# A change to a kernel

A Trainium2 kernel in raw Bass. Each change is traced through the code before it is run; then its result is given, and at the end why.

## The inputs

From the reference program:

~~~python
kernel_name = 'mk_gnn_preln_d1_gnn_r32_f8d3ec'
~~~

The reference program's inputs, by name, type and shape:

~~~text
x: float32 [50000, 128]
src: int32 [25000]
dst: int32 [25000]
L0_gnn_W1_0: float32 [256, 128]
L0_gnn_b1_0: float32 [128]
L0_gnn_W2_0: float32 [128, 128]
L0_gnn_b2_0: float32 [128]
L0_gnn_ln_g0: float32 [128]
L0_gnn_ln_b0: float32 [128]
L0_gnn_W1_1: float32 [256, 128]
L0_gnn_b1_1: float32 [128]
L0_gnn_W2_1: float32 [128, 128]
L0_gnn_b2_1: float32 [128]
L0_gnn_ln_g1: float32 [128]
L0_gnn_ln_b1: float32 [128]
~~~

## The kernel

This version passes the check below. Parts that the changes do not touch are left out, as marked.

~~~python
from contextlib import ExitStack
import concourse.bass as bass
from concourse import mybir
F32 = mybir.dt.float32
I32 = mybir.dt.int32
ALU = mybir.AluOpType
ACT = mybir.ActivationFunctionType
AX = mybir.AxisListType
P = 128
EPS = 1e-5
SLOPE = 0.01
RING = 4
W = 112
PE_ADDS = 2
LAG = 8
FIRST = -3
EARLY = LAG - 3
class Group:
    def __init__(self, i, c):
        self.i, self.c = i, c
        self.static = isinstance(i, int)
        self.slot, self.half = c % RING, c % 2
        self.active = not self.static or 0 <= c < Group.COUNT
        self.last = self.static and c == Group.COUNT - 1
    def __add__(self, k):
        return Group(self.i, self.c + k)
    def __sub__(self, k):
        return Group(self.i, self.c - k)
    @property
    def n(self):
        return self.c if self.static else self.i * RING + self.c
    @property
    def before(self):
        return min(self.n, Group.COUNT) if self.static else self.n
    @property
    def q(self):
        return self.c // RING if self.static else self.i + self.c // RING
    @property
    def n2(self):
        return self.c // 2 if self.static else self.i * 2 + self.c // 2
def build(nc, x, src, dst, weights, out):
    N, D = x.shape
    E = src.shape[0]
    NODE_TILES = -(-N // P)
    ROW = 2 * P
    PAIRS = -(-E // ROW)
    EDGE_TILES = 2 * PAIRS
    NPAD = -(-N // (4 * P)) * 4 * P
    SUM_TILES = NPAD // P + 1
    GROUPS = NPAD // (4 * P)
    assert GROUPS == PAIRS and GROUPS % 2 == 0
    Group.COUNT = GROUPS
    LAST_STEP = GROUPS + LAG + 5
    LOOP_FROM = LAG + 8
    LOOPS = (GROUPS - 3 - LOOP_FROM) // RING
    LAST_LOADS = N // P - (GROUPS - 1) * 4 + 1
    COLS = 16
    LINES = NODE_TILES // COLS + 1
    STARTS = LINES * COLS
    PB, CB = P.bit_length() - 1, COLS.bit_length() - 1
    AHEAD = 448
    PAD = 98304.0
    LAST = N - P
    h_dram = [nc.dram_tensor(f"h{l}_rows", [NPAD, D], F32, kind="Internal").ap() for l in range(2)]
    sums_dram = nc.dram_tensor("sums_rows", [SUM_TILES * P, D], F32, kind="Internal").ap()
    b_dram = nc.dram_tensor("b_rows", [(PAIRS + 1) * ROW, D + 1], F32, kind="Internal").ap()
    starts_dram = nc.dram_tensor("starts", [STARTS], I32, kind="Internal").ap()
    with ExitStack() as ctx:
        def sb(name, shape, dt=F32):
            return ctx.enter_context(nc.sbuf_tensor(name, shape, dt))
        def sem(name):
            return ctx.enter_context(nc.semaphore(name))
# ... lines 73 to 84 left out
        vec_row = sb("vec_row", [1, 2, 4, D])
        vecs = sb("vecs", [P, 2, 4, D])
        psum = [ctx.enter_context(nc.psum_tensor(f"psum{i}", [P, 4, P], F32)) for i in range(8)]
        blanks_made = sem("blanks_made")
# ... lines 89 to 92 left out
        edges_cast = sem("edges_cast")
        cols_made = sem("cols_made")
        downs_made = sem("downs_made")
        waited = sem("waited")
# ... lines 97 to 121 left out
        b_blank = sb("b_blank", [P, 2, D + 1])
        turned = sem("turned")
        setup_done = sem("setup_done")
        earlier = sb("earlier", [P, P])
# ... lines 126 to 150 left out
        CONSTS = 13
        FLAG = 4
        row_mean = sb("row_mean", [P, 2])
        biases = sb("biases", [P, 2, 2, D])
        PARTS = 3
        KINDS = 4 * PARTS
# ... lines 157 to 170 left out
        MASKS = 11
        NODE_V = [5, 7, 8]
        EDGE_V, EDGE_T = 13, 6
# ... lines 174 to 211 left out
        def per_layer(name):
            return [sem(f"{name}{l}") for l in range(2)]
# ... lines 214 to 234 left out
        def in_slot(slot):
            return (GROUPS - slot + RING - 1) // RING
        def root_active(l, s):
            return not s.static or (-1 if l == 0 else LAG + 3) <= s.n <= GROUPS + LAG + 2
        def root_count(l, s):
            return s.n + 1 - (-1 if l == 0 else LAG + 3)
        def rows_normalised(l, s):
            pair, nodes = l == 0 and (s + 1).active, l == 0 and (s - LAG + 2).active
            return (0 if pair else 2), (6 if nodes else 2)
        def wait_apart(eng, semaphore, value):
            eng.wait_ge(semaphore, value)
            eng.sem_inc(waited, 1)
        def sp_general(sp):
            def node_step(k, base, n):
                table = x if k == 0 else sums_dram
                sp.dma_start(g_rows[:, 0, :], table[bass.ds(base, P), :]).then_inc(node_in[k], 16)
                if k == 2:
                    sp.dma_start(g_x[:, :], x[bass.ds(base, P), :]).then_inc(node_in[k], 16)
                wait_apart(sp, node_vector[k], NODE_V[k] * n + NODE_V[k])
                target = (h_dram[0], h_dram[1], out)[k]
                sp.dma_start(target[bass.ds(base, P), :], g_node[:, 4, :]).then_inc(node_out[k], 16)
                wait_apart(sp, node_out[k], 16 * n + 16)
            sp.wait_ge(setup_done, 3)
            sp.wait_ge(early_done, 4)
            for half in range(2):
                sp.wait_ge(b_out[0][half], 16 * len(range(half, EARLY - 1, 2)))
            for k in range(3):
                if k:
# ... lines 263 to 268 left out
        def pool_general(pool):
            pool.wait_ge(early_done, 4)
            for e in range(EARLY + 3):
                pool.wait_ge(xj_in[0][e % RING], 32 * (e // RING + 1))
            for l in range(2):
# ... lines 274 to 284 left out
        def scalar_general(act):
            act.wait_ge(early_done, 4)
            for k in range(3):
                with act.Fori(0, NODE_TILES) as n:
                    act.wait_ge(node_vector[k], NODE_V[k] * n + 2)
                    nc.scalar.activation(g_root[:, 0:1], g_mean[:, 1:2], ACT.Sqrt,
                                         bias=eps_col[:, 0:1]).then_inc(node_root[k], 1)
        def vector_general(dve):
            dve.wait_ge(early_done, 4)
            def node_steps(k, n, steps):
                def step(ins):
                    steps[0] += 1
                    ins.then_inc(node_vector[k], 1)
                    wait_apart(dve, node_vector[k], NODE_V[k] * n + steps[0])
# ... lines 299 to 308 left out
                step(nc.vector.tensor_scalar(g_node[:, 0, :], g_rows[:, 0, :], g_mean[:, 0:1], g_root[:, 1:2],
                                             ALU.subtract, ALU.mult))
                step(nc.vector.tensor_tensor(g_node[:, 1, :], g_node[:, 0, :], vecs[:, k - 1, 2, :], ALU.mult))
                step(nc.vector.tensor_tensor(g_node[:, 2, :], g_node[:, 1, :], vecs[:, k - 1, 3, :], ALU.add))
                last = g_node[:, 4, :] if k == 1 else g_node[:, 3, :]
                step(nc.vector.scalar_tensor_tensor(last, g_node[:, 2, :], SLOPE, g_node[:, 2, :], ALU.mult, ALU.max))
                if k == 2:
                    step(nc.vector.tensor_tensor(g_node[:, 4, :], g_node[:, 3, :], g_x[:, :], ALU.add))
            def edge_steps(l, t):
                count = [0]
                def step(ins):
                    count[0] += 1
                    ins.then_inc(edge_vector[l], 1)
                    wait_apart(dve, edge_vector[l], EDGE_V * t + count[0])
# ... lines 323 to 335 left out
                dve.wait_ge(edge_tensor[l], EDGE_T * t + 3)
                step(nc.vector.tensor_tensor(g_hid[:, 0, :], psum[2][:, 0, :], vecs[:, l, 0, :], ALU.add))
                step(nc.vector.scalar_tensor_tensor(g_hid[:, 1, :], g_hid[:, 0, :], SLOPE, g_hid[:, 0, :],
                                                    ALU.mult, ALU.max))
                dve.wait_ge(edge_tensor[l], EDGE_T * t + 4)
                step(nc.vector.tensor_copy(g_hidT[:, :], psum[3][:, 0, :]))
                dve.wait_ge(edge_tensor[l], EDGE_T * t + 5)
                step(nc.vector.tensor_tensor(g_msg[:, 0, :], psum[4][:, 0, :], vecs[:, l, 1, :], ALU.add))
                dve.wait_ge(edge_tensor[l], EDGE_T * t + 6)
                step(nc.vector.tensor_tensor(g_msg[:, 1, :], psum[5][:, 0, :], g_rows[:, 2, :], ALU.add))
# ... lines 346 to 358 left out
                    def after(dve_steps):
                        pe.wait_ge(edge_vector[l], EDGE_V * t + dve_steps)
# ... lines 361 to 378 left out
        def need(eng, semaphore, count):
            if not isinstance(count, int) or count > 0:
                eng.wait_ge(semaphore, count)
        def need_apart(eng, semaphore, count):
            if not isinstance(count, int):
                wait_apart(eng, semaphore, count)
            elif count > 0:
                eng.wait_ge(semaphore, count)
        def run_steps(eng, step, first):
            for s in range(first, LOOP_FROM):
                step(Group(0, s))
            with eng.Fori(0, LOOPS) as i:
                for u in range(RING):
                    step(Group(i, LOOP_FROM + u))
            for s in range(LOOP_FROM + RING * LOOPS, LAST_STEP + 1):
                step(Group(0, s))
        def load_nodes(eng, table, to, g, signal):
            if table is x and g.last:
                whole = (N - g.n * 4 * P) // P
                for j in range(whole):
                    eng.dma_start(to[:, g.slot, j, :], x[g.n * 4 * P + j * P:g.n * 4 * P + (j + 1) * P, :]).then_inc(signal[g.slot], 16)
                eng.dma_start(to[0:N % P, g.slot, whole, :], x[N - N % P:N, :]).then_inc(signal[g.slot], 16)
            else:
                eng.dma_start(to[:, g.slot, :, :],
                              table[bass.ds(g.n * (4 * P), 4 * P), :].rearrange("(j p) d -> p j d", p=P)).then_inc(signal[g.slot], 16)
        def store_nodes(eng, l, o):
            if l == 1 and o.last:
                whole = (N - o.n * 4 * P) // P
                eng.dma_start(out[o.n * 4 * P:o.n * 4 * P + whole * P, :].rearrange("(j p) d -> p j d", p=P),
                              w_out[:, o.slot, 0:whole, :]).then_inc(stored[l][o.slot], 16)
                eng.dma_start(out[N - N % P:N, :], w_out[0:N % P, o.slot, whole, :]).then_inc(stored[l][o.slot], 16)
            else:
                eng.dma_start((h_dram[1], out)[l][bass.ds(o.n * (4 * P), 4 * P), :].rearrange("(j p) d -> p j d", p=P),
                              w_out[:, o.slot, :, :]).then_inc(stored[l][o.slot], 16)
        def store_pair(eng, l, e):
            need_apart(eng, b_made[l], e.n + 1)
            eng.dma_start(b_dram[bass.ds(e.n * ROW, ROW), :].rearrange("(k p) d -> p k d", p=P),
                          w_b[:, e.half, :, :]).then_inc(b_out[l][e.half], 16)
        def sp_steps(sp, l):
            nodes = x if l == 0 else h_dram[1]
            starts = [sp.alloc_register(f"start{l}_{j}") for j in range(4)]
            def step(s):
                a = s - LAG
                g = a + 3
                if g.active:
                    need_apart(sp, h_made[l] if l == 0 else x_selected[l], g.n - 3)
                    load_nodes(sp, nodes, w_x, g, x_in[l])
                w = a + 3
                if w.active:
                    sp.load(starts, start_row[0:1, bass.ds(w.n * 4, 4)])
                    need_apart(sp, windows_added[l], w.n - 3)
                    p = w + 2 if not w.static or w.n + 2 < PAIRS else Group(0, PAIRS - 1)
                    need_apart(sp, b_out[l][0], (p.n2 + 1) * 16)
                    need_apart(sp, b_out[l][1], ((p + 1).n2) * 16)
                    for j in range(4):
                        at = sp.snap(starts[j], min_val=0, max_val=E)
                        sp.dma_start(w_win[0:W, w.slot, j, :], b_dram[bass.ds(at, W), :]).then_inc(win_in[l][w.slot], 16)
                e, o = s - 1, a - 6
                if l == 0 and e.active:
                    store_pair(sp, l, e)
                if o.active:
                    need_apart(sp, leaked[l], o.n + 1)
                    store_nodes(sp, l, o)
            return step
        def all_stored(sp, l):
            for slot in range(RING):
                sp.wait_ge(stored[l][slot], 16 * in_slot(slot) + (16 if l == 1 and slot == (GROUPS - 1) % RING else 0))
            for half in range(2):
                sp.wait_ge(b_out[l][half], 16 * (PAIRS // 2))
        def pool_steps(pool, l):
            table = x if l == 0 else h_dram[1][0:N, :]
            b_all = vecs[:, l, 3, :].unsqueeze(1).to_broadcast([P, 4, D])
            def step(s):
                e, e1, a = s + 3, s + 1, s - LAG
                f = a - 3
                if l == 0 and e1.active:
                    need_apart(pool, shift_made[l], root_count(l, s))
                    need_apart(pool, hj_turned[l], e1.n - 1)
                    for k in range(2):
                        last = pool.tensor_scalar(w_hj[:, e1.half, k, :], w_xj[:, e1.slot, k, :], w_inv[:, k:k + 1],
                                                  w_shift[:, k:k + 1], ALU.mult, ALU.add)
                    last.then_inc(hj_made[l], 1)
                if f.active:
                    need_apart(pool, leaked[l] if l == 0 else sloped, f.n - 1)
                    need_apart(pool, scaled[l], f.n + 1)
                    pool.tensor_tensor(w_fin[:, f.half, :, :], w_scaled[:, f.half, :, :], b_all, ALU.add).then_inc(biased[l], 1)
                if e.active:
                    if not e.static or e.n >= RING:
                        need_apart(pool, xj_in[l][e.slot], e.q * 32)
                    pool.tensor_copy(w_idx[:, e.slot, :], src_cols[:, bass.ds(e.n * 2, 2)]).then_inc(index_made[l], 1)
                    need_apart(pool, hj_made[l] if l == 0 else hj_turned[l], e.n - 3)
                    need_apart(pool, index_made[l], e.n + 1)
                    for k in range(2):
                        pool.indirect_dma_start(w_xj[:, e.slot, k, :], None, table,
                                                bass.IndirectOffsetOnAxis(w_idx[:, e.slot, k:k + 1], 0)).then_inc(xj_in[l][e.slot], 16)
# ... lines 474 to 476 left out
            def normalise(n, first):
                for j in range(first, first + 2):
                    last = nc.scalar.activation(w_h[:, n.slot, j, :], w_x[:, n.slot, j, :], ACT.Identity,
                                                bias=w_shift[:, 2 + j:3 + j], scale=w_inv[:, 2 + j:3 + j])
                return last
# ... lines 482 to 494 left out
            def step(s):
                e, a = s, s - LAG
                if l == 1:
                    take_roots(s)
                t, n, g, q, eb = a + 1, a + 2, a - 1, a - 2, s - 1
                if l == 0 and t.active:
                    normalise(t, 2).then_inc(h_made[l], 1)
                if a.active:
                    act.wait_ge(x_selected[l], a.n + 1)
                    need(act, h_summed[l], a.n)
                    nc.scalar.activation(w_xiT[:, :], p_xiT[:, :], selected).then_inc(xiT_copied[l], 1)
                if eb.active:
                    if not eb.static or eb.n >= 2:
                        act.wait_ge(b_out[l][eb.half], eb.n2 * 16)
                    nc.scalar.activation(w_b[:, eb.half, :, D], dst_cols[:, bass.ds(eb.n * 2, 2)], ACT.Copy)
                    act.wait_ge(b_summed[l], eb.n + 1)
                    nc.scalar.activation(w_b[:, eb.half, :, 0:D], p_b, ACT.Copy).then_inc(b_made[l], 1)
                if l == 0:
                    take_roots(s)
                if g.active:
                    act.wait_ge(aggregated[l], g.n + 1)
                    need(act, y_summed[l], g.n)
                    nc.scalar.activation(w_agT[:, :], p_agT[:, :], ACT.Copy).then_inc(agT_copied[l], 1)
                if l == 0 and t.active:
                    act.wait_ge(edges_counted, t.n + 1)
                    if e.active:
                        act.wait_ge(hj_turned[l], e.n + 1)
                    nc.scalar.activation(edge_counts[:, bass.ds(t.n * P, P)], p_counts, ACT.Copy).then_inc(counts_copied, 1)
                if e.active:
                    act.wait_ge(hj_turned[l], e.n + 1)
                    need(act, b_summed[l], e.n)
                    nc.scalar.activation(w_hjT[:, :, :], p_hjT, selected).then_inc(hjT_copied[l], 1)
                if l == 0 and a.active:
                    act.wait_ge(h_summed[l], a.n + 1)
                    need(act, hid_made[l], a.n - 1)
                    nc.scalar.activation(w_z[0:W, a.half, 0:PE_ADDS, :], p_h[0:W, 0:PE_ADDS, :], ACT.Copy,
                                         scale=SLOPE).then_inc(slope_made, 1)
                if l == 0 and n.active:
                    act.wait_ge(shift_made[l], root_count(l, s))
                    need(act, x_selected[l], n.n - 3)
                    normalise(n, 0)
                if t.active:
                    act.wait_ge(oh_turned[l], t.n + 1)
                    need(act, x_selected[l], t.n - 1)
                    nc.scalar.activation(w_ohT[:, t.half, :, :], p_ohT[:, :, 0:W], ACT.Copy).then_inc(ohT_copied[l], 1)
                if q.active:
                    act.wait_ge(y_summed[l], q.n + 1)
                    for j in range(4):
                        last = nc.scalar.activation(w_sq[:, j, :], p_y[q.half][:, j, :], ACT.Square,
                                                    accum_out=w_ssq[:, q.half, j:j + 1])
                    last.then_inc(squared[l], 1)
                if l == 1:
                    v = a - 3
                    if eb.active:
                        store_pair(act, l, eb)
                    if v.active:
                        need_apart(act, leaked[l], v.n - 3)
                        load_nodes(act, x, w_xf, v, xf_in)
            return step
        def vector_steps(dve, l):
            g_all = vecs[:, l, 2, :]
            def leaky(o):
                if o.active:
                    dve.wait_ge(biased[l], o.n + 1)
                    if l == 0:
                        if not o.static or o.n >= RING:
                            dve.wait_ge(stored[l][o.slot], o.q * 16)
                        to, signal = w_out[:, o.slot, :, :], leaked[l]
                    else:
                        need(dve, leaked[l], o.n - 1)
                        to, signal = w_pos[:, o.half, :, :], sloped
                    nc.vector.scalar_tensor_tensor(to, w_fin[:, o.half, :, :], SLOPE, w_fin[:, o.half, :, :], ALU.mult,
                                                   ALU.max).then_inc(signal, 1)
# ... lines 568 to 664 left out
                    need(pe, counts_copied, t.n)
                    need(pe, hjT_copied[l], e.before)
                    pe.wait_ge(oh_made[l], t.n + 1)
                    for j in range(4):
                        last = nc.tensor.matmul(p_counts, tile_ones[:, j, :], oh_b[0:W, t.slot, j, :, 1], start=(j == 0), stop=(j == 3))
                    last.then_inc(edges_counted, 1)
                if e.active:
                    if l == 0:
                        need(pe, counts_copied, t.n)
                        pe.wait_ge(hj_made[l], e.n + 1)
                    else:
                        pe.wait_ge(xj_in[l][e.slot], (e.q + 1) * 32)
                    need(pe, hjT_copied[l], e.n)
                    for k in range(2):
                        rows = w_hj[:, e.half, k, :] if l == 0 else w_xj[:, e.slot, k, :]
                        last = nc.tensor.transpose(p_hjT[:, k, :], rows, ident[:, :])
                    last.then_inc(hj_turned[l], 1)
                if a.active:
                    pe.wait_ge(xiT_copied[l], a.n + 1)
                    need(pe, hid_made[l], a.n)
                    for j in range(4):
                        with_window = l == 0 and j < PE_ADDS
                        last = nc.tensor.matmul(p_h[0:W, j, :], w_xiT[:, j * W:(j + 1) * W], w1d[l][:, :], start=True,
                                                stop=not with_window)
                        if with_window:
                            last = nc.tensor.matmul(p_h[0:W, j, :], ident[0:W, 0:W], w_win[0:W, a.slot, j, 0:D], start=False, stop=True)
                    last.then_inc(h_summed[l], 1)
                if e.active:
                    need(pe, b_made[l], e.n)
                    if e.static:
                        pe.wait_ge(biases_made, l + 1)
                    nc.tensor.matmul(p_b, part_ones[:, :], bias_rows[0:PARTS, l, 0, :].unsqueeze(1).to_broadcast([PARTS, 2, D]),
                                     start=True, stop=False)
                    pe.wait_ge(hjT_copied[l], e.n + 1)
                    for k in range(2):
                        last = nc.tensor.matmul(p_b[:, k, :], w_hjT[:, k, :], w1b, start=False, stop=(k == 1))
                    last.then_inc(b_summed[l], 1)
                if t.active:
                    pe.wait_ge(oh_made[l], t.n + 1)
                    need(pe, ohT_copied[l], t.n)
                    for j in range(4):
                        last = nc.tensor.transpose(p_ohT[:, j, 0:W], oh_b[0:W, t.slot, j, :, 1], ident_b[0:W, 0:W])
                    last.then_inc(oh_turned[l], 1)
                if g.active:
                    if l == 0:
                        pe.wait_ge(counts_copied, g.n + 1)
                    need(pe, scaled[l], g.n - 1)
                    nc.tensor.matmul(p_y[g.half][:, :, :], edge_counts[:, bass.ds(g.n * P, P)], b2_block[:, l, :, :], start=True, stop=False)
                    pe.wait_ge(agT_copied[l], g.n + 1)
                    for j in range(4):
                        last = nc.tensor.matmul(p_y[g.half][:, j, :], w_agT[:, j * P:(j + 1) * P], w2c[l][:, :], start=False,
                                                stop=(j == 3))
                    last.then_inc(y_summed[l], 1)
            return step
        block = ctx.enter_context(nc.Block())
        @block.sync
        def _(sp):
            sp.wait_ge(masks_made, MASKS)
            full, rest = E // ROW, E % ROW
            for c, a in enumerate((src, dst)):
                sp.dma_start(edge_rows[0:full, c, :],
                             a[0:full * ROW].rearrange("(p c) -> p c", c=ROW)).then_inc(edges_loaded, 16)
                sp.dma_start(edge_rows[full:PAIRS, c, 0:rest],
                             a[full * ROW:E].rearrange("(p c) -> p c", p=1)).then_inc(edges_loaded, 16)
            sp.dma_start(next_in[0:full, :], dst[1:full * ROW + 1].rearrange("(p c) -> p c", c=ROW)).then_inc(edges_loaded, 16)
            sp.dma_start(next_in[full:PAIRS, 0:rest - 1],
                         dst[full * ROW + 1:E].rearrange("(p c) -> p c", p=1)).then_inc(edges_loaded, 16)
            for l in range(2):
                W1, b1, W2, b2, g, b = weights[l]
                sp.dma_start(w1[l][:, :, :], W1.rearrange("(a p) n -> p a n", a=2)).then_inc(weights_loaded, 16)
                sp.dma_start(w2[l][:, :], W2).then_inc(weights_loaded, 16)
                for c, v in enumerate((b1, b2, g, b)):
                    sp.dma_start(vec_row[0:1, l, c, :], v.rearrange("(a d) -> a d", a=1)).then_inc(weights_loaded, 16)
            sp.wait_ge(masks_made, MASKS)
            sp.wait_ge(blank_set, 2)
            sp.dma_start(b_dram[PAIRS * ROW:, :].rearrange("(k p) d -> p k d", p=P), b_blank[:, :, :]).then_inc(b_padded, 16)
            sp.wait_ge(table_made, 1)
            sp.dma_start(starts_dram.rearrange("(q r) -> q r", q=LINES), start_table[:, :]).then_inc(starts_out, 16)
            sp.wait_ge(starts_out, 16)
            sp.dma_start(start_row[:, :], starts_dram.rearrange("(a n) -> a n", a=1)).then_inc(starts_in, 16)
            sp.wait_ge(b_padded, 16)
            pair_step = sp_steps(sp, 0)
            for s in range(FIRST, EARLY):
                pair_step(Group(0, s))
            sp.sem_inc(early_done, 1)
            sp.wait_ge(flag_made, 1)
            ok = sp.value_load(flag[0:1, 0:1], min_val=0, max_val=1)
            with sp.If(ok == 1):
                run_steps(sp, pair_step, EARLY)
                all_stored(sp, 0)
                run_steps(sp, sp_steps(sp, 1), FIRST)
                all_stored(sp, 1)
            with sp.Else():
                sp_general(sp)
        @block.gpsimd
        def _(pool):
            pool.memset(edge_rows[:, 0, :], 0).then_inc(masks_made, 1)
            pool.iota(edge_rows[:, 1, :].rearrange("p (a c) -> p a c", a=2), pattern=[[0, 2], [1, P]],
                      base=NPAD, channel_multiplier=0).then_inc(masks_made, 1)
            pool.iota(lane_dump[:, :], pattern=[[0, 1]], base=NPAD, channel_multiplier=1,
                      allow_small_or_imprecise_dtypes=True).then_inc(blanks_made, 1)
            pool.memset(ident[:, :], 0.0).then_inc(blanks_made, 1)
            pool.memset(earlier[:, :], 1.0).then_inc(blanks_made, 1)
            pool.memset(part_mask[:, :, :], 0.0).then_inc(blanks_made, 1)
            pool.memset(lower_lines[:, :], 1.0).then_inc(blanks_made, 1)
            pool.wait_ge(blanks_made, 5)
            pool.affine_select(out=lower_lines[:, :], in_=lower_lines[:, :], compare_op=ALU.is_gt, fill=0.0, base=0,
                               pattern=[[1, LINES]], channel_multiplier=-1).then_inc(masks_made, 1)
            pool.affine_select(out=part_mask[:, :, :], in_=part_mask[:, :, :], compare_op=ALU.not_equal, fill=1.0, base=0,
                               pattern=[[-PARTS, 4], [-1, PARTS]], channel_multiplier=1).then_inc(masks_made, 1)
            pool.affine_select(out=ident[:, :], in_=ident[:, :], compare_op=ALU.not_equal, fill=1.0, base=0,
                               pattern=[[-1, P]], channel_multiplier=1).then_inc(masks_made, 1)
            pool.affine_select(out=earlier[:, :], in_=earlier[:, :], compare_op=ALU.is_gt, fill=0.0, base=0,
                               pattern=[[-1, P]], channel_multiplier=1).then_inc(masks_made, 1)
            pool.memset(next_in[:, :], int(PAD)).then_inc(masks_made, 1)
            pool.iota(node_iota[:, :, :], pattern=[[P, 4], [1, P]], base=0, channel_multiplier=0,
                      allow_small_or_imprecise_dtypes=True).then_inc(masks_made, 1)
            pool.iota(group_neg[:, :], pattern=[[-4 * P, GROUPS]], base=0, channel_multiplier=0,
                      allow_small_or_imprecise_dtypes=True).then_inc(masks_made, 1)
            pool.iota(number[:, :], pattern=[[1, LINES]], base=0, channel_multiplier=0,
                      allow_small_or_imprecise_dtypes=True).then_inc(masks_made, 1)
            pool.iota(even_rate[:, :], pattern=[[P * E // N, NODE_TILES]], base=0, channel_multiplier=0,
                      allow_small_or_imprecise_dtypes=True).then_inc(masks_made, 1)
            pool.memset(b_blank[:, :, 0:D], 0.0).then_inc(blank_set, 1)
            pool.memset(b_blank[:, :, D:D + 1], -1.0).then_inc(blank_set, 1)
            pair_step = pool_steps(pool, 0)
            pool.wait_ge(cols_made, 4)
            for s in range(FIRST, EARLY):
                pair_step(Group(0, s))
            pool.sem_inc(early_done, 1)
            pool.wait_ge(flag_made, 1)
            ok = pool.value_load(flag[0:1, 0:1], min_val=0, max_val=1)
            with pool.If(ok == 1):
                run_steps(pool, pair_step, EARLY)
                for slot in range(RING):
                    pool.wait_ge(stored[0][slot], 16 * in_slot(slot))
                run_steps(pool, pool_steps(pool, 1), FIRST)
            with pool.Else():
                pool_general(pool)
        @block.scalar
        def _(act):
            pair_step = scalar_steps(act, 0)
            act.wait_ge(cols_made, 4)
            for s in range(FIRST, EARLY):
                pair_step(Group(0, s))
            act.sem_inc(early_done, 1)
            act.wait_ge(flag_made, 1)
            ok = act.value_load(flag[0:1, 0:1], min_val=0, max_val=1)
            with act.If(ok == 1):
                run_steps(act, pair_step, EARLY)
                run_steps(act, scalar_steps(act, 1), FIRST)
            with act.Else():
                scalar_general(act)
        @block.vector
        def _(dve):
            nc.vector.memset(eps_col[:, :], EPS).then_inc(consts_set, 1)
            nc.vector.memset(g_zero[:, :], 0.0).then_inc(consts_set, 1)
            nc.vector.memset(ones_row[:, :], 1.0).then_inc(consts_set, 1)
            nc.vector.memset(ones_col[:, :], 1.0).then_inc(consts_set, 1)
            nc.vector.memset(part_ones[:, :], 1.0).then_inc(consts_set, 1)
            nc.vector.memset(below_col[:, :, COLS:COLS + 1], 1.0).then_inc(consts_set, 1)
            nc.vector.memset(w_root[:, :], 1.0).then_inc(consts_set, 1)
            nc.vector.memset(w_mean[:, :, :], 0.0).then_inc(consts_set, 1)
            nc.vector.memset(w_x[:, :, :, :], 0.0).then_inc(consts_set, 1)
            nc.vector.memset(tile_ones[:, :, :], 0.0).then_inc(counted, 1)
            dve.wait_ge(counted, 1)
            for j in range(4):
                nc.vector.memset(tile_ones[:, j, PARTS * j:PARTS * (j + 1)], 1.0).then_inc(consts_set, 1)
            hands = [0]
            def step(ins):
                hands[0] += 1
                ins.then_inc(hand, 1)
                dve.wait_ge(hand, hands[0])
            dve.wait_ge(edges_loaded, 96)
            nc.vector.tensor_copy(edge_rows_f[:, :, :], edge_rows[:, :, :]).then_inc(edges_cast, 1)
            step(nc.vector.tensor_copy(next_rows[:, :], next_in[:, :]))
            dve.wait_ge(edges_cast, 1)
            step(nc.vector.tensor_tensor(down[:, :], edge_rows_f[:, 1, :], next_rows[:, :], ALU.is_gt))
            nc.vector.tensor_reduce(downs[:, :], down[:, :], AX.X, ALU.add).then_inc(downs_made, 1)
            dve.wait_ge(turned, 1)
            for k in range(2):
                nc.vector.tensor_copy(src_cols[:, k:EDGE_TILES:2], psum[k][:, 0, 0:PAIRS]).then_inc(cols_made, 1)
                nc.vector.tensor_copy(dst_cols[:, k:EDGE_TILES:2], psum[k][:, 1, 0:PAIRS]).then_inc(cols_made, 1)
            dve.wait_ge(cols_made, 4)
            dve.wait_ge(masks_made, MASKS)
            nc.vector.tensor_copy(ident_b[:, :], ident[:, :]).then_inc(cols_made, 1)
            step(nc.vector.tensor_copy(dst_int[:, 0, :], dst_cols[:, :]))
            nc.vector.tensor_scalar(dst_int[:, 1, :], dst_int[:, 0, :], PB + CB, None, ALU.arith_shift_right).then_inc(parts_made, 1)
            nc.vector.tensor_scalar(dst_int[:, 2, :], dst_int[:, 0, :], PB, COLS - 1, ALU.arith_shift_right,
                                    ALU.bitwise_and).then_inc(parts_made, 1)
            dve.wait_ge(parts_made, 2)
            step(nc.vector.tensor_copy(dst_part[:, :, :], dst_int[:, 1:3, :]))
            def compare(half):
                ts = slice(half * PAIRS, (half + 1) * PAIRS)
                for to, part, width, op in ((in_line, 0, LINES, ALU.is_equal), (below_col, 1, COLS, ALU.is_lt)):
                    last = nc.vector.tensor_tensor(to[:, ts, 0:width], dst_part[:, part, ts].unsqueeze(2).to_broadcast([P, PAIRS, width]),
                                                   number[:, 0:width].unsqueeze(1).to_broadcast([P, PAIRS, width]), op)
                last.then_inc(counted, 1)
            def derive_weights(l):
                nc.vector.tensor_tensor(w1d[l][:, :], w1[l][:, 0, :], w1[l][:, 1, :], ALU.subtract).then_inc(cols_made, 1)
                step(nc.vector.tensor_copy(vecs[:, l, :, :], psum[2 + l][:, :, :]))
                for whole, less in ((w2[l][:, :], w2c[l][:, :]), (vecs[:, l, 1, :], biases[:, l, 1, :])):
                    step(nc.vector.tensor_reduce(row_mean[:, 0:1], whole, AX.X, ALU.add))
                    step(nc.vector.tensor_scalar(row_mean[:, 1:2], row_mean[:, 0:1], 1.0 / D, None, ALU.mult))
                    step(nc.vector.tensor_scalar(less, whole, row_mean[:, 1:2], None, ALU.subtract))
                step(nc.vector.tensor_copy(biases[:, l, 0, :], vecs[:, l, 0, :]))
                step(nc.vector.tensor_copy(bias_parts[:, 0, :, :], biases[0:KINDS, l, :, :]))
                step(nc.vector.tensor_tensor(bias_rest[:, :, :], biases[0:KINDS, l, :, :], bias_parts[:, 0, :, :], ALU.subtract))
                step(nc.vector.tensor_copy(bias_parts[:, 1, :, :], bias_rest[:, :, :]))
                step(nc.vector.tensor_tensor(bias_parts[:, 2, :, :], bias_rest[:, :, :], bias_parts[:, 1, :, :], ALU.subtract))
                step(nc.vector.tensor_scalar(bias_rows[:, l, :, :], bias_parts[:, 0, :, :], kind_mask[:, 0:1], None, ALU.mult))
                for p in range(1, PARTS):
                    last = nc.vector.scalar_tensor_tensor(bias_rows[:, l, :, :], bias_parts[:, p, :, :], kind_mask[:, p:p + 1],
                                                          bias_rows[:, l, :, :], ALU.mult, ALU.add)
                    step(last)
                nc.vector.tensor_tensor(b2_block[:, l, :, :], bias_rows[:, l, 1, :].unsqueeze(1).to_broadcast([KINDS, 4, D]),
                                        tile_mask[:, :].unsqueeze(2).to_broadcast([KINDS, 4, D]), ALU.mult).then_inc(biases_made, 1)
            nc.vector.tensor_reduce(tile_mask[:, :], part_mask[:, :, :], AX.X, ALU.add)
            step(nc.vector.tensor_reduce(kind_mask[:, :], part_mask[:, :, :].rearrange("r j p -> r p j"), AX.X, ALU.add))
            pair_step = vector_steps(dve, 0)
            compare(0)
            for s in range(FIRST, 0):
                pair_step(Group(0, s))
            compare(1)
            dve.wait_ge(turned, 3)
            step(nc.vector.tensor_copy(line_counts[:, :], psum[7][0:LINES, 0, COLS:COLS + 1]))
            nc.vector.memset(bad[:, 7:8], 0.0).then_inc(lines_counted, 1)
            pair_step(Group(0, 0))
            dve.wait_ge(turned, 4)
            step(nc.vector.tensor_copy(line_counts[:, :], psum[0][0:LINES, 0, 0:1]))
            nc.vector.tensor_scalar(start_table[:, :], psum[7][0:LINES, 0, 0:COLS], line_counts[:, :], None,
                                    ALU.add).then_inc(table_made, 1)
            dve.wait_ge(weights_loaded, 16 * 12)
            derive_weights(0)
            pair_step(Group(0, 1))
            dve.wait_ge(starts_in, 16)
            step(nc.vector.tensor_copy(start_f[:, :], start_row[:, :]))
            step(nc.vector.tensor_tensor(excess[:, 0, :], start_f[:, 1:NODE_TILES + 1], start_f[:, 0:NODE_TILES], ALU.subtract))
            step(nc.vector.tensor_tensor(excess[:, 1, :], start_f[:, 0:NODE_TILES], even_rate[:, :], ALU.subtract))
            step(nc.vector.tensor_reduce(bad[:, 0:2], excess[:, :, :], AX.X, ALU.max))
            step(nc.vector.tensor_scalar(bad[:, 2:3], bad[:, 0:1], float(W), None, ALU.is_le))
            step(nc.vector.tensor_scalar(bad[:, 3:4], bad[:, 1:2], float(AHEAD), bad[:, 2:3], ALU.is_le, ALU.mult))
            step(nc.vector.tensor_scalar(bad[:, 4:5], psum[4][0:1, 0, 0:1], 0.0, bad[:, 3:4], ALU.is_equal, ALU.mult))
            step(nc.vector.tensor_copy(flag[:, :], bad[:, FLAG:FLAG + 1]))
            for s in range(2, EARLY - 1):
                pair_step(Group(0, s))
            derive_weights(1)
            pair_step(Group(0, EARLY - 1))
            dve.wait_ge(consts_set, CONSTS)
            dve.wait_ge(cols_made, 7)
            nc.vector.memset(g_root[:, :], 0.0).then_inc(setup_done, 3)
            dve.wait_ge(setup_done, 3)
            nc.vector.memset(bad[:, 6:7], 0.0).then_inc(flag_made, 1)
            dve.wait_ge(flag_made, 1)
            ok = dve.value_load(flag[0:1, 0:1], min_val=0, max_val=1)
            with dve.If(ok == 1):
                run_steps(dve, pair_step, EARLY)
                run_steps(dve, vector_steps(dve, 1), FIRST)
            with dve.Else():
                vector_general(dve)
        @block.tensor
        def _(pe):
            pe.wait_ge(masks_made, MASKS)
            pe.wait_ge(edges_cast, 1)
            for k in range(2):
                for c in range(2):
                    last = nc.tensor.transpose(psum[k][:, c, 0:PAIRS], edge_rows_f[:, c, k * P:k * P + P],
                                               ident[0:PAIRS, 0:PAIRS])
            last.then_inc(turned, 1)
            pe.wait_ge(consts_set, CONSTS)
            pe.wait_ge(weights_loaded, 16 * 12)
            for l in range(2):
                nc.tensor.matmul(psum[2 + l][:, :, :], ones_row[0:1, :], vec_row[0:1, l, :, :], start=True, stop=True)
            pe.wait_ge(downs_made, 1)
            nc.tensor.matmul(psum[4][0:1, 0, 0:1], downs[:, :], ones_col[0:PAIRS, :], start=True, stop=True).then_inc(turned, 1)
            pair_step = tensor_steps(pe, 0)
            for t in range(EDGE_TILES):
                if t % PAIRS == 0:
                    pe.wait_ge(counted, t // PAIRS + 2)
                last = nc.tensor.matmul(psum[7][0:LINES, 0, 0:COLS + 1], in_line[:, t, :], below_col[:, t, :], start=(t == 0),
                                        stop=(t == EDGE_TILES - 1))
            last.then_inc(turned, 1)
            pe.wait_ge(lines_counted, 1)
            nc.tensor.matmul(psum[0][0:LINES, 0, 0:1], lower_lines[:, :], line_counts[:, :], start=True,
                             stop=True).then_inc(turned, 1)
            for s in range(FIRST, EARLY):
                pair_step(Group(0, s))
            pe.sem_inc(early_done, 1)
            pe.wait_ge(flag_made, 1)
            ok = pe.value_load(flag[0:1, 0:1], min_val=0, max_val=1)
            with pe.If(ok == 1):
                run_steps(pe, pair_step, EARLY)
                run_steps(pe, tensor_steps(pe, 1), FIRST)
            with pe.Else():
                tensor_general(pe)
def kernel(x, src, dst, L0_gnn_W1_0, L0_gnn_b1_0, L0_gnn_W2_0, L0_gnn_b2_0, L0_gnn_ln_g0, L0_gnn_ln_b0,
           L0_gnn_W1_1, L0_gnn_b1_1, L0_gnn_W2_1, L0_gnn_b2_1, L0_gnn_ln_g1, L0_gnn_ln_b1):
    import numpy as _np
    import concourse.bacc as _bacc
    from concourse.bass_utils import run_bass_kernel_spmd as _run
    given = dict(x=x, src=src, dst=dst, W1_0=L0_gnn_W1_0, b1_0=L0_gnn_b1_0, W2_0=L0_gnn_W2_0, b2_0=L0_gnn_b2_0,
                 g_0=L0_gnn_ln_g0, b_0=L0_gnn_ln_b0, W1_1=L0_gnn_W1_1, b1_1=L0_gnn_b1_1, W2_1=L0_gnn_W2_1,
                 b2_1=L0_gnn_b2_1, g_1=L0_gnn_ln_g1, b_1=L0_gnn_ln_b1)
    nc = _bacc.Bacc("TRN2", target_bir_lowering=False, num_devices=1)
    arrays, aps = {}, {}
    for name, a in given.items():
        a = _np.ascontiguousarray(a)
        arrays[f"in_{name}"] = a
        aps[name] = nc.dram_tensor(f"in_{name}", a.shape, mybir.dt.from_np(a.dtype), kind="ExternalInput").ap()
    out = nc.dram_tensor("out", list(aps["x"].shape), F32, kind="ExternalOutput").ap()
    weights = [tuple(aps[f"{v}_{l}"] for v in ("W1", "b1", "W2", "b2", "g", "b")) for l in range(2)]
    build(nc, aps["x"], aps["src"], aps["dst"], weights, out)
    r = _run(nc, [arrays], core_ids=[0])
    return r.results[0]["out"]
~~~

## The check

Each version is built for the chip and then run in the instruction-level simulator with its race detector on. The run must end, and the outputs must be finite and agree with the reference within bounds. A version can fail by a data race, a semaphore race, a deadlock, NaN or inf, wrong values, a read of memory that it has not written, or a refusal by the build. The simulator fills memory that was never written with NaN and refuses most reads of bytes that still belong to an earlier tile. The race detector takes semaphore waits and drains, with what follows from them, as order. Queue order serves between TensorE's matmuls and transposes, except in the row-tile case below; on another engine it does not order a compute instruction's write after an earlier compute instruction's read, whatever the distance. It also counts as data races, when nothing orders them, two engines on one PSUM bank and 32-partition quadrant, reads included; two matmuls from different row tiles of one tiling mode into one bank and quadrant; and two Pool instructions in which different Q7 cores both read or both write the same 16 partitions, the cores being counted from each operand's start partition. A wait on an engine's compute instruction covers its earlier compute instructions. Most reads of SBUF or PSUM bytes last written under another tensor's name are refused, padding included.

## Change 1, to the kernel above

~~~diff
--- before.py
+++ after.py
@@ -862,7 +862,6 @@
                 last.then_inc(counted, 1)
             def derive_weights(l):
                 nc.vector.tensor_tensor(w1d[l][:, :], w1[l][:, 0, :], w1[l][:, 1, :], ALU.subtract).then_inc(cols_made, 1)
-                step(nc.vector.tensor_copy(vecs[:, l, :, :], psum[2 + l][:, :, :]))
                 for whole, less in ((w2[l][:, :], w2c[l][:, :]), (vecs[:, l, 1, :], biases[:, l, 1, :])):
                     step(nc.vector.tensor_reduce(row_mean[:, 0:1], whole, AX.X, ALU.add))
                     step(nc.vector.tensor_scalar(row_mean[:, 1:2], row_mean[:, 0:1], 1.0 / D, None, ALU.mult))
@@ -894,9 +893,12 @@
             step(nc.vector.tensor_copy(line_counts[:, :], psum[0][0:LINES, 0, 0:1]))
             nc.vector.tensor_scalar(start_table[:, :], psum[7][0:LINES, 0, 0:COLS], line_counts[:, :], None,
                                     ALU.add).then_inc(table_made, 1)
+            pair_step(Group(0, 1))
             dve.wait_ge(weights_loaded, 16 * 12)
+            dve.wait_ge(turned, 2)
+            for l in range(2):
+                step(nc.vector.tensor_copy(vecs[:, l, :, :], psum[2 + l][:, :, :]))
             derive_weights(0)
-            pair_step(Group(0, 1))
             dve.wait_ge(starts_in, 16)
             step(nc.vector.tensor_copy(start_f[:, :], start_row[:, :]))
             step(nc.vector.tensor_tensor(excess[:, 0, :], start_f[:, 1:NODE_TILES + 1], start_f[:, 0:NODE_TILES], ALU.subtract))
@@ -906,21 +908,23 @@
             step(nc.vector.tensor_scalar(bad[:, 3:4], bad[:, 1:2], float(AHEAD), bad[:, 2:3], ALU.is_le, ALU.mult))
             step(nc.vector.tensor_scalar(bad[:, 4:5], psum[4][0:1, 0, 0:1], 0.0, bad[:, 3:4], ALU.is_equal, ALU.mult))
             step(nc.vector.tensor_copy(flag[:, :], bad[:, FLAG:FLAG + 1]))
-            for s in range(2, EARLY - 1):
+            for s in range(2, EARLY):
                 pair_step(Group(0, s))
-            derive_weights(1)
-            pair_step(Group(0, EARLY - 1))
             dve.wait_ge(consts_set, CONSTS)
-            dve.wait_ge(cols_made, 7)
+            dve.wait_ge(cols_made, 6)
             nc.vector.memset(g_root[:, :], 0.0).then_inc(setup_done, 3)
             dve.wait_ge(setup_done, 3)
             nc.vector.memset(bad[:, 6:7], 0.0).then_inc(flag_made, 1)
             dve.wait_ge(flag_made, 1)
             ok = dve.value_load(flag[0:1, 0:1], min_val=0, max_val=1)
+            setup_steps = hands[0]
             with dve.If(ok == 1):
                 run_steps(dve, pair_step, EARLY)
+                derive_weights(1)
                 run_steps(dve, vector_steps(dve, 1), FIRST)
+            hands[0] = setup_steps
             with dve.Else():
+                derive_weights(1)
                 vector_general(dve)
         @block.tensor
         def _(pe):
~~~

### Trace

1. The diff, in order.
 - `derive_weights` loses the copy `psum[2 + l]` -> `vecs[:, l]`.
 - `pair_step(Group(0, 1))` on DVE moves ahead of `weights_loaded` and `derive_weights(0)`. A `turned` >= 2 wait and both `vecs` copies are added before `derive_weights(0)`.
 - Early loop becomes `range(2, EARLY)`, and `derive_weights(1)` leaves it. The `cols_made` wait goes from 7 to 6.
 - `derive_weights(1)` is placed in both branches, with `hands[0]` saved and restored.

2. `vecs` copies. Does PE fill banks 2 and 3 first? The two matmuls precede `.then_inc(turned, 1)` on psum[4], which gives `turned` 2. DVE has already waited for 4 and PE increments in order, so both reads are covered. `vecs[:, 1]` is written before `flag_made`, so Pool's layer-1 read of `b_all` follows it.

3. `cols_made`: four column copies, `ident_b`, and `w1d[0]` make 6 before the flag. The seventh increment is now inside a branch. The wait for 6 agrees.

4. `hand`: both branches start from `setup_steps`. Only one runs, and the restored Python count makes the Else waits match. The semaphore is incremented and waited only on DVE in printed lines. This closes.

5. Layer-1 weights. PE reads `w1d[1]`, `w2c[1]`, `b2_block[:, 1]`. Before its first `p_b` in layer 1 it executes `pe.wait_ge(biases_made, l + 1)`, that is 2, since `e.static` holds. That increment is the last instruction of `derive_weights(1)`, and the wait covers earlier DVE writes. The first reads at s = 8 or later come afterwards. Layer 0 uses other `l` slices. DVE needs only layer-0 work to reach this point, so there is no cycle here.

6. DVE step 1 moved ahead of `derive_weights(0)`. Can it finish without `biases_made` 1? PE's first `p_b` (e = 0, static) waits `biases_made` >= 1, and `b_summed[0]` 1 is incremented only after it. `derive_weights(0)` alone supplies that first increment.

7. ScalarE at s = 1: `eb = s - 1` is 0, active. Its lines are `act.wait_ge(b_summed[l], eb.n + 1)`, value 1, then the copy into `w_b`, and only afterwards, for l == 0, `take_roots(s)`. At s = 0, `eb` is -1 and inactive, so `take_roots(0)` needed no biases. The third root (s = -1, 0, 1) therefore comes only after `b_summed` 1.

8. Does DVE step 1 wait for that third root? `vector_steps` is partly left out, and so is `take_roots`, but printed counts limit what it may do. Pool at step s waits `shift_made[l]` >= `root_count(l, s)` = s + 2: 1 at s = -1, 3 at s = 1, 6 at s = 4. Pool's early loop ends at s = 4, then raises `early_done`. `vector_general` starts with `dve.wait_ge(early_done, 4)`. So in the Else path DVE must have produced six shifts within its steps -3..4, or Pool would never reach `early_done`. `root_active` opens at s = -1, so ScalarE also takes its sixth root in step 4. A shift built from the inverse root at step s thus pairs with `take_roots(s)`. A deferral by one DVE step would leave Pool one shift short at the Else branch.

9. The trip by hand in the new order.
 - DVE finishes steps 0 and `table_made`, then enters step 1, publishes its statistics and waits for the third root.
 - ScalarE in step 1 waits `b_summed` >= 1, before that root.
 - PE transposes pair 0, then waits `biases_made` >= 1 before `p_b`.
 - DVE would issue that increment in `derive_weights(0)`, which is now behind step 1.
 
 The cycle is DVE -> ScalarE -> PE -> DVE. In the old order DVE passed `derive_weights(0)` after step 0, whose root was free of `b_summed`, so the chain was open.

10. Can another engine break it? Pool in step 1 waits `shift_made` 3, which is stuck too. SP's first `store_pair` waits `b_made` 1, behind the same ScalarE block. SP's `starts_in` work is independent and supplies no bias. No other printed line increments `biases_made`.

11. `range(2, EARLY)` covers steps 2, 3, 4 as before, so step coverage is complete; it is simply never reached.

12. Weighing: slice order, semaphore totals and the move of `derive_weights(1)` close. The moved step 1 forms a wait cycle on every schedule, resting on the inference of step 8 about the left-out DVE body. The forecast is a hang during setup, before any output is stored.

Verdict before the run: it deadlocks (chance of passing: 6 in 100).

### Result

The version deadlocked.

~~~text
DeadlockException: Deadlock detected!
simulate(): machine quiescent with 16 timeline(s) still parked — deadlock:
  Core 0: ACT waits for PE, PE waits for DVE, DVE waits for ACT.
  The program has branches, so an instruction said to be still to come may never run.
  Core 0: ACT is stuck at I-3526 (Activation, kernel.py:511): b_summed0 (Sem238) is 0 and must be >= 1. PE I-8303 (Matmult, kernel.py:700) would add 1, but comes 2 instructions after I-8300, where PE is stuck; 25 more instructions would add to it.
  Core 0: PE is stuck at I-8300 (Matmult, kernel.py:696): biases_made (Sem141) is 0 and must be >= 1. DVE I-5645 (TensorTensor, kernel.py:879) would add 1, but comes 21 instructions after I-5606, where DVE is stuck; 2 more instructions would add to it.
  Core 0: DVE is stuck at I-5606 (EventSemaphore, just before kernel.py:606): rooted0 (Sem190) is 2 and must be >= 3. ACT I-3529 (Activation, kernel.py:489) would add 1, but comes 2 instructions after I-3526, where ACT is stuck; 35 more instructions would add to it.
  Core 0: SP is stuck at I-80 (DMACopy, kernel.py:415): b_made0 (Sem240) is 0 and must be >= 1. ACT I-3526 (Activation, kernel.py:511) would add 1, but ACT is stuck at it; 25 
~~~

## Trying a fix

Step 9 found this cycle. DVE waits in step 1 for `rooted0` 3 (it is 2), ScalarE before that root for `b_summed0` 1, and PE for `biases_made` 1, which `derive_weights(0)` supplies 21 DVE instructions later. Step 1 must follow that call.

~~~diff
--- before.py
+++ after.py
@@ -894,5 +894,4 @@
             nc.vector.tensor_scalar(start_table[:, :], psum[7][0:LINES, 0, 0:COLS], line_counts[:, :], None,
                                     ALU.add).then_inc(table_made, 1)
-            pair_step(Group(0, 1))
             dve.wait_ge(weights_loaded, 16 * 12)
             dve.wait_ge(turned, 2)
@@ -900,4 +899,5 @@
                 step(nc.vector.tensor_copy(vecs[:, l, :, :], psum[2 + l][:, :, :]))
             derive_weights(0)
+            pair_step(Group(0, 1))
             dve.wait_ge(starts_in, 16)
             step(nc.vector.tensor_copy(start_f[:, :], start_row[:, :]))
~~~

`biases_made` reaches 1 before DVE enters step 1, so PE, ScalarE and then the third root can proceed. The `vecs` copies stay hoisted, and `derive_weights(1)` stays in both branches. PE's layer-1 wait for `biases_made` 2 covers its weights, and `cols_made` reaches 6 before the flag. The risk is a left-out wait for the seventh `cols_made` or a left-out early reader of layer-1 constants; both look unlikely. Chance of passing: 87 in 100.

The patched version passed the check.

The pass confirms that restoring step 1's place cures the cycle; the patched version was not run on a chip. It gives up only the move of step 1 ahead of the weights wait. The cause's "Step 1 must follow that call" is too strong: `biases_made` 1 has only to come before step 1's root wait, and moving `take_roots(s)` ahead of ScalarE's `eb` block might also open the cycle; that is untried and rests on the left-out lines of DVE's step. The forecast's "left-out wait" rested on unseen lines.

## Why change 1 failed

An increment must not follow, on its own queue, a wait that depends on it through other engines. The rule follows from the code's semaphore waits. Before the change, `derive_weights(0)` ahead of step 1 protected these lines. The waits are real, so a chip would hang too; the Trainium skill's page on debugging hangs names unsatisfiable waits as a usual cause.

The trace in hindsight. The forecast of a deadlock was right. Steps 6, 7 and 9 decided it, and they hold.

Step 8 inferred the root wait in the left-out DVE body from Pool's printed counts and `early_done`. The message settles it: DVE is stuck on `rooted0`. Step 10's claim about SP is confirmed by the wait on `b_made0`.

The first run stopped in the setup and could not test steps 2 to 5. The patched version keeps the hoisted `vecs` copies, the `cols_made` wait for 6 and `derive_weights(1)` in both branches, and it passed. That supports those closings on the path that the check took; one run takes only one of the two branches.

To carry over. When a change puts a semaphore increment behind waits that it used to precede on the same engine, follow each of those waits through the other engines, and check whether one of them needs that increment.
